# A change to a kernel

A Trainium2 kernel in raw Bass. Each change is traced through the code before it is run; then its result is given, and at the end why.

## The inputs

From the reference program:

~~~python
kernel_name = 'mk_vit_tower_postln_d2_tok_img768_r4_07f5bb'
~~~

The reference program's inputs, by name, type and shape:

~~~text
x: float32 [64, 3, 64, 64]
L0_tok_ln_gamma: float32 [3840]
L0_tok_ln_beta: float32 [3840]
L0_tok_w: float32 [3840, 192]
L0_tok_b: float32 [192]
L0_attn_w_qkv: float32 [576, 192]
L0_attn_w_proj: float32 [192, 192]
L0_attn_b_proj: float32 [192]
L0_ffn_ln1_g: float32 [192]
L0_ffn_ln1_b: float32 [192]
L0_ffn_qkv_w: float32 [192, 576]
L0_ffn_proj_w: float32 [192, 192]
L0_ffn_proj_b: float32 [192]
L0_ffn_ln2_g: float32 [192]
L0_ffn_ln2_b: float32 [192]
L0_ffn_gate_w: float32 [192, 8]
L0_ffn_gate_b: float32 [8]
L0_ffn_w1: float32 [8, 192, 768]
L0_ffn_b1: float32 [8, 768]
L0_ffn_w2: float32 [8, 768, 192]
L0_ffn_b2: float32 [8, 192]
L1_attn_W_in: float32 [192, 768]
L1_attn_conv_w: float32 [384, 1, 4]
L1_attn_conv_b: float32 [384]
L1_attn_W_x: float32 [384, 416]
L1_attn_W_dt: float32 [384, 384]
L1_attn_b_dt: float32 [384]
L1_attn_A_log: float32 [384, 16]
L1_attn_D: float32 [384]
L1_attn_W_out: float32 [384, 192]
L1_ffn_gate_weight: float32 [8, 192]
L1_ffn_gate_bias: float32 [8]
L1_ffn_w1: float32 [8, 128, 192]
L1_ffn_w2: float32 [8, 192, 128]
L1_ffn_w3: float32 [8, 128, 192]
L1_ffn_sw1: float32 [128, 192]
L1_ffn_sw2: float32 [192, 128]
L1_ffn_sw3: float32 [128, 192]
~~~

## The kernel

This version passes the check below. Parts that the changes do not touch are left out, as marked.

~~~python
import concourse.bass as bass
from concourse import mybir
from contextlib import ExitStack
F32 = mybir.dt.float32
BF16 = mybir.dt.bfloat16
ALU = mybir.AluOpType
ACT = mybir.ActivationFunctionType
AX = mybir.AxisListType
IMAGES, CHANNELS, SIDE, PATCH = 64, 3, 64, 16
SEQ = (SIDE // PATCH) ** 2
TOKENS = IMAGES * SEQ
DIM, HEADS = 192, 12
HD = DIM // HEADS
HALF = DIM // 2
HH = HEADS // 2
P = 128
BT = 256
U = BT // P
BLOCKS = TOKENS // BT
# ... lines 20 to 35 left out
C_NEG = C_MASK + 32
C_HEAD = C_NEG + 32
C_TRI = C_HEAD + HH
C_CNT = C_TRI + 64
C_END = C_CNT + PK
# ... lines 41 to 44 left out
        self.sem, self.per = sem, per
    def at(self, i, k):
        return i * self.per + k
# ... lines 48 to 62 left out
def tower(nc, d, out):
    ctx = ExitStack()
    with ctx:
# ... lines 66 to 69 left out
        def signal(name, per=1):
            return Signal(ctx.enter_context(nc.semaphore(name)), per)
        cst = sb("cst", [P, C_END])
        ident = cst[:, C_IDENT:C_IDENT + P]
        mask = cst[:, C_MASK:C_MASK + 32]
        neg = cst[:, C_NEG:C_NEG + 32]
        tri = cst[:, C_TRI:C_TRI + 64].rearrange("p (e f) -> p e f", e=8)
        cnt = cst[0:PR, C_CNT:C_CNT + PK]
# ... lines 78 to 80 left out
        ln12 = sb("ln12", [HALF, 8])
        tokgb = sb("tokgb", [PR, 2, SHIFTS, PK])
        qkv_w = [sb(f"qkv_w{n}", [HALF, 2, 3 * DIM]) for n in range(2)]
        proj_w = [sb(f"proj_w{n}", [HALF, 2, DIM]) for n in range(2)]
        gate0_w = sb("gate0_w", [HALF, 2, EXPERTS])
        w1 = [sb(f"w1_{n}", [HALF, 2, HIDDEN]) for n in range(2)]
# ... lines 87 to 89 left out
        in_w = sb("in_w", [HALF, 2, 2 * INNER])
# ... lines 91 to 94 left out
        gate1_w = sb("gate1_w", [HALF, 2, EXPERTS])
        f1_w = sb("f1_w", [HALF, 2, FFN * INTER])
        f3_w = sb("f3_w", [HALF, 2, FFN * INTER])
# ... lines 98 to 101 left out
        ones = sb("ones", [P, P])
# ... lines 103 to 105 left out
        pick = sb("pick", [HALF, 32], BF16)
        decay = sb("decay", [P, CH, STATE])
        xb = sb("xb", [PR, PK, BT])
        shared = sb("shared", [P, 2 * HH * BT])
        sq = shared[0:PR, 0:PK * BT].rearrange("p (k t) -> p k t", k=PK)
        kx = shared[0:HALF, :].rearrange("p (m h t) -> p m h t", m=2, h=HH)
# ... lines 112 to 120 left out
        hT = sb("hT", [HALF, 2, BT])
        qT = sb("qT", [HALF, 2, BT])
        kT = sb("kT", [HALF, 2, BT])
        vt = sb("vt", [P, U, DIM])
        l1 = sb("l1", [HALF, 2, 2 * BI])
# ... lines 126 to 129 left out
        oT = sb("oT", [HALF, 2, BT])
        h2T = sb("h2T", [HALF, 2, BT])
# ... lines 132 to 140 left out
        h3 = sb("h3", [P, U, DIM])
        h3T = sb("h3T", [HALF, 2, BT])
        h4T = sb("h4T", [HALF, 2, BT])
        LONG = CH * BT
        RAW = SHIFTS * PK * DIM
        long = sb("long", [P, RAW])
        at = [0]
# ... lines 148 to 154 left out
        h4, rb = (part(U * DIM).rearrange("p (u e) -> p u e", u=U) for _ in range(2))
# ... lines 156 to 163 left out
        bcT = sb("bcT", [HALF, BT], BF16)
# ... lines 165 to 169 left out
        fin = sb("fin", [P, U, DIM])
# ... lines 171 to 185 left out
        R = [bank(f"ring{n}") for n in range(3)]
        loads = ["cst", "tok", "rows", "attn1", "attn2", "gate0", "scan", "ffn"]
# ... lines 188 to 193 left out
        tok_mm = signal("tok_mm", 2)
# ... lines 195 to 202 left out
        k_ready = signal("k_ready", 2)
        kx_ready, v_ready = signal("kx_ready", 2), signal("v_ready", 2)
# ... lines 205 to 216 left out
        h3_ready = signal("h3_ready")
# ... lines 218 to 220 left out
        bc_mm, bc_in, bc_out, bc3_ready = signal("bc_mm"), signal("bc_in"), signal("bc_out"), signal("bc3_ready")
        dtp_mm, dtp_ready, dt_mm = signal("dtp_mm"), signal("dtp_ready"), signal("dt_mm")
        abs_done, exp_done, sp_ready = signal("abs_done"), signal("exp_done"), signal("sp_ready")
        t_bc, bcT_ready = signal("t_bc"), signal("bcT_ready")
        delta_ready, du_ready = signal("delta_ready"), signal("du_ready")
        STEPS = STATE // 2 * CH
        bcast_mm = signal("bcast_mm", STATE)
        dA_ready, dbu_ready, scan_ready, hc_ready, y_added = (signal(n, STEPS) for n in (
# ... lines 229 to 234 stand in the diff
        f13_mm, sg_ready, gg_ready, fy_mm, fy_taken = (signal(n, FFN) for n in (
            "f13_mm", "sg_ready", "gg_ready", "fy_mm", "fy_taken"))
        fin_ready, fin_free = signal("fin_ready"), signal("fin_free", 16)
        exp_a, neg_a, tokw_part = signal("exp_a"), signal("neg_a"), signal("tokw_part")
        dve_a, dve_m, dve_s, dve_b = (signal("dve_a", 29), signal("dve_m", 15), signal("dve_s", 19),
                                      signal("dve_b", 30))
        block = ctx.enter_context(nc.Block())
        @block.sync
        def _(sp):
            def load(name, *pairs):
                for dst, src in pairs:
                    sp.dma_start(dst, src).then_inc(ld[name].sem, 16)
            def load_x(i):
# ... lines 248 to 253 stand in the diff
                        if e >= 2:
                            sp.wait_ge(hid_mm.sem, hid_mm.at(i, (e - 1) * HM // 2))
                        elif not first(i):
                            sp.wait_ge(hid_mm.sem, hid_mm.at(i, 0))
                        sp.dma_start(w1[e % 2][:, :, :], d["w1"][e, :, :, :]).then_inc(w1_loaded[e % 2].sem, 16)
                    if e:
                        p = e - 1
                        if p >= 2:
                            sp.wait_ge(y_mm.sem, y_mm.at(i, p - 1))
                        elif not first(i):
                            sp.wait_ge(y_mm.sem, y_mm.at(i, 0))
                        sp.dma_start(w2[p % 2][:, :, :], d["w2"][p, :, :, :]).then_inc(w2_loaded[p % 2].sem, 16)
            sp.sem_inc(fin_free.sem, 16)
            load("cst", (cst[:, :], d["cst"]), (tokgb[:, :, :, :], d["tokgb"]))
            for s in range(SHIFTS):
                load("tok", (wraw[:, s, :, :], d["tok_w"][:, s, :, :]))
            load_x(0)
            load("rows", (rows[:, :], d["rows"].partition_broadcast(P)), (ln12[:, :], d["ln12"]),
                 (cols[:, :, :], d["cols"]), (b1[:, :], d["b1"]))
            load("attn1", (qkv_w[0][:, :, :], d["qkv1"]), (proj_w[0][:, :, :], d["proj1"]))
            load("attn2", (qkv_w[1][:, :, :], d["qkv2"]), (proj_w[1][:, :, :], d["proj2"]))
            load("gate0", (gate0_w[:, :, :], d["gate0"]), (b2[:, :], d["b2"]))
            load("scan", (in_w[:, :, :], d["in_w"]), (x_w[:, :, :], d["x_w"]),
                 (dt_w[:, :, :], d["dt_w"]), (out_w[:, :, :], d["out_w"]))
            load("ffn", (gate1_w[:, :, :], d["gate1"]), (f1_w[:, :, :], d["f1"]), (f3_w[:, :, :], d["f3"]),
                 (f2_w[:, :, :], d["f2"]))
# ... lines 280 to 290 stand in the diff
            def mm(o, l, r, first=True, last=True):
                return nc.tensor.matmul(o, l, r, start=first, stop=last)
            def turn(src, dst, sig):
                for h in range(2):
                    for u in range(U):
                        ins = nc.tensor.transpose(dst[0:HALF, h * BT + u * P:h * BT + (u + 1) * P],
                                                  src[:, u, h * HALF:(h + 1) * HALF], ident)
# ... lines 298 to 300 left out
            loaded("cst", 2)
            loaded("tok", SHIFTS)
            pe.wait_ge(ready.sem, 1)
            for s in range(SHIFTS):
                for k in range(PK):
                    ins = mm(X0[:, 0:DIM], tokgb[:, 1, s, k:k + 1].broadcast_to([PR, P]), wraw[:, s, k, :],
# ... lines 307 to 309 left out
            for k in range(PK):
                ins = mm(X1[:, 0:DIM], ones[0:PR, :], tokw[:, k, 0:DIM], k == 0, k == PK - 1)
            ins.then_inc(colsum_mm.sem, 1)
            for name, n in (("attn1", 2), ("attn2", 2)):
                loaded(name, n)
            def tok(a):
                pe.wait_ge(x_loaded.sem, x_loaded.at(a, 16))
                pe.wait_ge(ready.sem, 2)
                for u in range(U):
                    for k in range(PK):
# ... lines 320 to 325 stand in the diff
                        at = U * (DIM + 1) + u
                        ins = mm(X0[:, at:at + 1], sq[:, k, u * P:(u + 1) * P], cnt[:, k:k + 1],
                                 k == 0, k == PK - 1)
                ins.then_inc(tok_mm.sem, 1)
            def turn_input(n, a):
                pe.wait_ge(h_a.sem, h_a.at(a, n + 1))
                turn((h0, z)[n], X1, t_a)
            def queries_keys(n, a):
                pe.wait_ge(tc_a.sem, tc_a.at(a, 2 * n + 1))
                for part, bank_ in ((0, X0), (1, X1)):
                    for m in range(2):
                        at = part * DIM + m * HALF
                        for kk in range(2):
                            ins = mm(bank_[0:HALF, m * BT:(m + 1) * BT], qkv_w[n][:, kk, at:at + HALF],
# ... lines 340 to 348 left out
            def scores(n, a):
                pe.wait_ge(kx_ready.sem, kx_ready.at(a, n + 1))
                pe.wait_ge(v_ready.sem, v_ready.at(a, n + 1))
                for u, bank_ in ((0, X0), (1, X1)):
                    for g in range(4):
                        at = u * P + 32 * g
                        for m in range(2):
                            ins = mm(bank_[32 * g:32 * g + 32, m * HH * 32:(m + 1) * HH * 32],
                                     qT[:, m, at:at + 32], kx[:, m, :, at:at + 32])
# ... lines 358 to 413 left out
            def expert_out(e, m):
                pe.wait_ge(w2_loaded[e % 2].sem, w2_loaded[e % 2].at(m, 16 * (e // 2 + 1)))
                pe.wait_ge(hid_ready.sem, hid_ready.at(m, (e + 1) * HM // 2))
                if e == 0:
                    pe.wait_ge(acc0_ready.sem, acc0_ready.at(m, 1))
                else:
                    pe.wait_ge(y_taken.sem, y_taken.at(m, e))
                for u in range(U):
                    for k in range(HM):
                        ins = mm(Y[:, u * DIM:(u + 1) * DIM], he[e % 2][:, k, u * P:(u + 1) * P],
                                 w2[e % 2][:, k, :], k == 0, k == HM - 1)
                ins.then_inc(y_mm.sem, 1)
            def turn_h3(m):
                pe.wait_ge(h3_ready.sem, h3_ready.at(m, 1))
                turn(h3, X0, t_h3)
# ... lines 429 to 459 left out
            def turn_bc(m):
                pe.wait_ge(bc3_ready.sem, bc3_ready.at(m, 1))
                for u in range(U):
                    ins = nc.tensor.transpose(Yb[0:HALF, u * P:(u + 1) * P],
# ... lines 464 to 466 left out
            def spread(e, b):
# ... lines 468 to 470 left out
                for part in range(2):
# ... lines 472 to 475 left out
                    for k in range(2):
                        s = part * STATE + 2 * e + k
                        ins = mm(R[(2 * e + part) % 3][:, k * BT:(k + 1) * BT],
                                 pick[:, s:s + 1].broadcast_to([HALF, P]), bcT[:, :])
                    ins.then_inc(bcast_mm.sem, 1)
            def scan_out(b):
                pe.wait_ge(yz_ready.sem, yz_ready.at(b, 1))
                for u in range(U):
                    for c in range(CH):
                        ins = mm(R[1][:, u * DIM:(u + 1) * DIM], yy[:, c, u * P:(u + 1) * P], out_w[:, c, :],
                                 c == 0, c == CH - 1)
                ins.then_inc(out_mm.sem, 1)
            def turn_h4(b):
                pe.wait_ge(h4_ready.sem, h4_ready.at(b, 1))
                turn(h4, R[2], t_h4)
            def gate1(b):
                pe.wait_ge(h4T_ready.sem, h4T_ready.at(b, 1))
                for u in range(U):
                    for kk in range(2):
                        ins = mm(R[0][:, u * 8:u * 8 + 8], h4T[:, kk, u * P:(u + 1) * P], gate1_w[:, kk, :],
                                 kk == 0, kk == 1)
                ins.then_inc(gate1_mm.sem, 1)
            def ffn_in(e, b):
# ... lines 499 to 502 left out
                for at, w in ((0, f1_w), (BT, f3_w)):
                    for kk in range(2):
                        ins = mm(R[(e + 1) % 2][:, at:at + BT], w[:, kk, e * INTER:(e + 1) * INTER],
                                 h4T[:, kk, :], kk == 0, kk == 1)
                ins.then_inc(f13_mm.sem, 1)
            def ffn_out(e, b):
                pe.wait_ge(gg_ready.sem, gg_ready.at(b, e + 1))
                if e:
                    pe.wait_ge(fy_taken.sem, fy_taken.at(b, e))
                for u in range(U):
                    ins = mm(R[2][:, u * DIM:(u + 1) * DIM], gg[e % 2][:, u * P:(u + 1) * P], f2_w[:, e, :])
                ins.then_inc(fy_mm.sem, 1)
# ... lines 515 to 526 stand in the diff
                    turn_input(0, a)
                if b is not None:
                    spread(1, b)
                if m is not None:
                    gate_bias(m)
                    expert_out(0, m)
                if a is not None:
                    queries_keys(0, a)
# ... lines 535 to 540 left out
                if m is not None:
                    expert_out(1, m)
# ... lines 543 to 550 left out
                if m is not None:
                    expert_out(2, m)
# ... lines 553 to 560 left out
                if m is not None:
                    expert_out(3, m)
# ... lines 563 to 570 left out
                if m is not None:
                    expert_out(4, m)
# ... lines 573 to 580 left out
                if m is not None:
                    expert_out(5, m)
                if a is not None:
                    weigh_values(1, a)
                if m is not None:
                    hidden(7, m)
                if a is not None:
                    turn_heads(1, a)
                if b is not None:
                    spread(7, b)
                if m is not None:
# ... lines 592 to 606 stand in the diff
                if b is not None:
                    ffn_in(0, b)
                    ffn_in(1, b)
                    ffn_out(0, b)
                    ffn_in(2, b)
                    ffn_out(1, b)
                    ffn_in(3, b)
                    ffn_out(2, b)
# ... lines 615 to 636 left out
            with pe.Fori(1, BLOCKS - 1) as i:
                step(i + 1, i, i - 1)
            step(None, BLOCKS - 1, BLOCKS - 2)
            step(None, None, BLOCKS - 1)
        @block.scalar
        def _(act):
            act.wait_ge(ld["cst"].sem, 32)
            act.wait_ge(ld["rows"].sem, 64)
            def two(ap):
                return ap.rearrange("p (u e) -> p u e", u=U)
            def two96(bank_):
                return bank_[0:HALF, :].rearrange("p (h t) -> p h t", h=2)
# ... lines 649 to 654 left out
            def squares(a):
                act.wait_ge(x_loaded.sem, x_loaded.at(a, 16))
                act.activation(sq[:, :, :], xb[:, :, :], ACT.Square).then_inc(sq_ready.sem, 1)
# ... lines 658 to 666 left out
            def queries_keys(a):
                act.wait_ge(qk_mm.sem, qk_mm.at(a, 2))
                act.activation(qT[:, :, :], two96(X0), ACT.Copy).then_inc(q_ready.sem, 1)
                act.activation(kT[:, :, :], two96(X1), ACT.Copy).then_inc(k_ready.sem, 1)
            def values(n, a):
                act.wait_ge(v_mm.sem, v_mm.at(a, n + 1))
                act.activation(vt[:, :, :], two(X0[:, 0:U * DIM]), ACT.Copy).then_inc(v_ready.sem, 1)
            def heads_out(a):
                act.wait_ge(pv_mm.sem, pv_mm.at(a, 1))
                act.activation(ot[:, :, :], two(X0[:, 0:U * DIM]), ACT.Copy).then_inc(o_ready.sem, 1)
# ... lines 677 to 697 left out
            def turned_h3(m):
                act.wait_ge(t_h3.sem, t_h3.at(m, 1))
                act.activation(h3T[:, :, :], two96(X0), ACT.Copy).then_inc(h3T_ready.sem, 1)
# ... lines 701 to 737 left out
            def turned_bc(m):
                act.wait_ge(t_bc.sem, t_bc.at(m, 1))
                act.activation(bcT[:, :], Yb[0:HALF, 0:BT], ACT.Copy).then_inc(bcT_ready.sem, 1)
# ... lines 741 to 754 left out
            def turned_h4(b):
                act.wait_ge(t_h4.sem, t_h4.at(b, 1))
                act.activation(h4T[:, :, :], two96(R[2]), ACT.Copy).then_inc(h4T_ready.sem, 1)
            def gate1_tanh(b):
                act.wait_ge(gate1_mm.sem, gate1_mm.at(b, 1))
                act.activation(th[:, :, :], two(R[0][:, 0:16]), ACT.Tanh, scale=0.5).then_inc(th_ready.sem, 1)
            def ffn_silu(e, b):
                act.wait_ge(f13_mm.sem, f13_mm.at(b, e + 1))
# ... lines 763 to 781 stand in the diff
                if m is not None:
                    gelu(1, m)
                if a is not None:
                    turned_h0(a)
                if b is not None:
                    decays(1, b)
                if m is not None:
                    gelu(2, m)
# ... lines 790 to 817 left out
                if a is not None:
                    softmax_exp(a)
                if b is not None:
                    decays(6, b)
                if m is not None:
                    gelu(7, m)
                if a is not None:
# ... lines 825 to 834 stand in the diff
                if b is not None:
                    ffn_silu(0, b)
                    ffn_silu(1, b)
                if m is not None:
                    u_silu(m)
                if b is not None:
                    ffn_silu(2, b)
# ... lines 842 to 847 left out
                if m is not None:
                    bc_exp(m)
                    softplus(m)
                if b is not None:
                    ffn_silu(6, b)
                if m is not None:
                    turned_bc(m)
# ... lines 855 to 861 stand in the diff
                step(i + 1, i, i - 1)
            step(None, BLOCKS - 1, BLOCKS - 2)
            step(None, None, BLOCKS - 1)
        @block.vector
        def _(dve):
            V = nc.vector
            ca, cm, cs, cb = (Chain(dve, s) for s in (dve_a, dve_m, dve_s, dve_b))
            V.memset(ones[:, :], 1.0)
# ... lines 870 to 873 left out
            dve.wait_ge(ld["cst"].sem, 32)
            V.tensor_copy(tokw[:, :, DIM:DIM + 1], cnt.unsqueeze(2))
# ... lines 876 to 879 left out
            dve.wait_ge(ld["tok"].sem, 16 * SHIFTS)
            for s in range(SHIFTS):
                for k in range(PK):
                    gain, w, o = tokgb[:, 0, s, k:k + 1], wraw[:, s, k, :], tokw[:, k, 0:DIM]
                    if s == 0:
                        ins = V.tensor_scalar(o, w, gain, None, ALU.mult)
                    else:
                        ins = V.scalar_tensor_tensor(out=o, in0=w, scalar=gain, in1=o, op0=ALU.mult, op1=ALU.add)
# ... lines 888 to 893 left out
            V.tensor_tensor(tok_bw[:, :], X0[:, 0:DIM], tok_b, ALU.add)
# ... lines 895 to 898 left out
            V.tensor_scalar(decay[:, :, :], decay[:, :, :], -1.0, None, ALU.mult).then_inc(neg_a.sem, 1)
            def norm(i, ch, src, dst, k, var, rs, bufs, done):
# ... lines 901 to 908 left out
                V.tensor_scalar(ve_[:, :], mv_[:, :, 1], EPS, None, ALU.add).then_inc(var.sem, 1)
                dve.wait_ge(rs.sem, rs.at(i, k))
                for u in range(U):
                    ins = V.tensor_scalar(dst[:, u, :], src[:, u, :], mv_[:, u, 0:1], rstd_[:, u:u + 1],
                                          ALU.subtract, ALU.mult)
# ... lines 914 to 918 left out
            def two(ap):
                return ap.rearrange("p (u e) -> p u e", u=U)
            def tok(a):
                ca.start(a)
                dve.wait_ge(tok_mm.sem, tok_mm.at(a, 2))
                sums = X0[:, DIM:2 * (DIM + 1):DIM + 1]
                ca.link(V.tensor_scalar(mv[:, :, 0], sums, -1.0 / PATCH_DIM, None, ALU.mult))
                ca.link(V.tensor_tensor(mv[:, :, 1], mv[:, :, 0], mv[:, :, 0], ALU.mult))
                ca.link(V.scalar_tensor_tensor(out=ve[:, :], in0=X0[:, U * (DIM + 1):U * (DIM + 1) + U], scalar=1.0 / PATCH_DIM,
                                               in1=mv[:, :, 1], op0=ALU.mult, op1=ALU.subtract))
                V.tensor_scalar(ve[:, :], ve[:, :], EPS, None, ALU.add).then_inc(var_a.sem, 1)
                for u in range(U):
                    n = ca.step(V.scalar_tensor_tensor(
                        out=tmp[:, u, :], in0=tok_cs[:, :], scalar=mv[:, u, 0:1],
                        in1=X0[:, u * (DIM + 1):u * (DIM + 1) + DIM], op0=ALU.mult, op1=ALU.add))
                ca.after(n)
                dve.wait_ge(rstd_a.sem, rstd_a.at(a, 1))
                for u in range(U):
                    ins = V.scalar_tensor_tensor(out=h0[:, u, :], in0=tmp[:, u, :], scalar=rstd[:, u:u + 1],
                                                 in1=tok_bw[:, :], op0=ALU.mult, op1=ALU.add)
                ins.then_inc(h_a.sem, 1)
            def qk_l1(a):
                dve.wait_ge(qk_mm.sem, qk_mm.at(a, 1))
                for n, b in ((0, X0), (1, X1)):
                    last = ca.step(V.tensor_reduce(
                        l1[:, :, n * BI:(n + 1) * BI], b[0:HALF, :].rearrange("p (m b n) -> p m b n", m=2, b=BI),
                        AX.X, ALU.add, apply_absolute_value=True))
                ca.after(last)
                ca.link(V.tensor_scalar(l1[:, :, :], l1[:, :, :], 1e-12, None, ALU.max))
                ca.link(V.reciprocal(l1[:, :, :], l1[:, :, :]))
                for n, b, o, sig in ((1, X1, kT, k_ready), (0, X0, qT, q_ready)):
                    for m in range(2):
                        ins = V.tensor_tensor(
                            o[:, m, :].rearrange("p (b n) -> p b n", b=BI),
# ... lines 953 to 958 stand in the diff
                    ins = V.transpose(pbd[r, :, r], pm[r, :, :, :].rearrange("p u h j -> p (u h) j"))
                ins.then_inc(pbd_ready.sem, 1)
            def linear_mask(a):
                dve.wait_ge(s_mm.sem, s_mm.at(a, 1))
                for u, b in ((0, X0), (1, X1)):
                    n = ca.step(V.tensor_tensor(
                        pm[:, u, :, :], b[:, 0:HEADS * 32].rearrange("p (h j) -> p h j", h=HEADS),
                        mask.unsqueeze(1).broadcast_to([P, HEADS, 32]), ALU.mult))
                ca.after(n)
                to_block_diagonal()
            def after_linear(a):
                dve.wait_ge(proj_mm.sem, proj_mm.at(a, 1))
                dve.wait_ge(h0b_ready.sem, h0b_ready.at(a, 1))
                ca.link(V.tensor_tensor(tmp[:, :, :], two(X0[:, 0:U * DIM]), hb[:, :, :], ALU.add))
# ... lines 973 to 975 left out
            def softmax_in(a):
                dve.wait_ge(s_mm.sem, s_mm.at(a, 2))
                for u, b in ((0, X0), (1, X1)):
                    n = ca.step(V.tensor_tensor(
                        pm[:, u, :, :], b[:, 0:HEADS * 32].rearrange("p (h j) -> p h j", h=HEADS),
                        neg.unsqueeze(1).broadcast_to([P, HEADS, 32]), ALU.add))
# ... lines 982 to 984 left out
                V.tensor_tensor(flat, flat, mx[:, :].unsqueeze(2).broadcast_to([P, U * HEADS, 32]),
                                ALU.subtract).then_inc(sm_in.sem, 1)
            def softmax_out(a):
                flat = pm[:, :, :, :].rearrange("p u h j -> p (u h) j")
                dve.wait_ge(sm_out.sem, sm_out.at(a, 1))
                to_block_diagonal()
                ca.link(V.tensor_reduce(mx[:, :], flat, AX.X, ALU.add))
                ca.link(V.reciprocal(mx[:, :], mx[:, :]))
            def heads_out(a):
                dve.wait_ge(pv_mm.sem, pv_mm.at(a, 2))
                V.tensor_tensor(ot[:, :, :].rearrange("p u (h d) -> p (u h) d", h=HEADS),
                                X0[:, 0:U * DIM].rearrange("p (x d) -> p x d", d=HD),
                                mx[:, :].unsqueeze(2).broadcast_to([P, U * HEADS, HD]), ALU.mult
                                ).then_inc(o_ready.sem, 1)
            def after_softmax(a):
                dve.wait_ge(proj_mm.sem, proj_mm.at(a, 2))
                dve.wait_ge(h1b_ready.sem, h1b_ready.at(a, 1))
                V.tensor_tensor(xm[:, :, :], two(X0[:, 0:U * DIM]), hb[:, :, :], ALU.add).then_inc(xm_ready.sem, 1)
# ... lines 1003 to 1005 left out
            def ranks(ch, vals, n, rk_, req_, rank_):
                a = vals.unsqueeze(2).broadcast_to([P, U, n, n])
                b = vals.unsqueeze(3).broadcast_to([P, U, n, n])
                ch.step(V.tensor_tensor(rk_[:, :, 0:n, 0:n], a, b, ALU.is_gt))
                ch.link(V.tensor_tensor(req_[:, :, 0:n, 0:n], a, b, ALU.is_equal))
                ch.link(V.tensor_tensor(req_[:, :, 0:n, 0:n], req_[:, :, 0:n, 0:n],
                                        tri[:, 0:n, 0:n].unsqueeze(1).broadcast_to([P, U, n, n]), ALU.mult))
                ch.link(V.tensor_tensor(rk_[:, :, 0:n, 0:n], rk_[:, :, 0:n, 0:n], req_[:, :, 0:n, 0:n], ALU.add))
                ch.link(V.tensor_reduce(rank_[:, :, 0:n], rk_[:, :, 0:n, 0:n], AX.X, ALU.add))
                ch.link(V.tensor_scalar(rank_[:, :, 0:n], rank_[:, :, 0:n], 1.5, None, ALU.is_lt))
            def over8(ap):
                return ap.broadcast_to([P, U, 8])
            def gate(m):
                cm.start(m)
                dve.wait_ge(gate_mm.sem, gate_mm.at(m, 1))
                cm.link(V.tensor_tensor(lg[:, :, :], two(Y[:, 0:16]), gate0_b.unsqueeze(1).broadcast_to([P, U, 8]),
                                        ALU.add))
# ... lines 1023 to 1026 left out
                cm.link(V.tensor_tensor(cw[:, :, :], ge[:, :, :], rank[:, :, :], ALU.mult))
                cm.link(V.tensor_reduce(g1[:, :, :], cw[:, :, :], AX.X, ALU.add))
                cm.link(V.reciprocal(g1[:, :, :], g1[:, :, :]))
                V.tensor_tensor(cw[:, :, :], cw[:, :, :], over8(g1[:, :, :]), ALU.mult).then_inc(cw_ready.sem, 1)
            def gate_bias(m):
# ... lines 1032 to 1035 left out
                V.tensor_tensor(acc[:, :, :], two(Y[:, 0:U * DIM]), acc[:, :, :], ALU.add
                                ).then_inc(acc0_ready.sem, 1)
            def add_expert(e, m):
# ... lines 1039 to 1043 left out
                for u in range(U):
                    ins = V.scalar_tensor_tensor(out=acc[:, u, :], in0=Y[:, u * DIM:(u + 1) * DIM],
                                                 scalar=cw[:, u, e:e + 1], in1=acc[:, u, :],
                                                 op0=ALU.mult, op1=ALU.add)
                ins.then_inc(y_taken.sem, 1)
            def after_experts(m):
                dve.wait_ge(y_taken.sem, y_taken.at(m, EXPERTS))
                norm(m, cm, acc, h3, 1, var_m, rstd_m, mb, h3_ready)
                cm.end()
            uc4 = uc.rearrange("p c (b n) -> p c b n", b=BI)
            def conv(m):
# ... lines 1055 to 1057 left out
                for k in range(TAPS):
                    for c in range(CH):
# ... lines 1060 to 1062 left out
                        if k == 0:
                            ins = V.tensor_scalar(uc4[:, c, :, :], src, w, None, ALU.mult)
                        else:
                            ins = V.scalar_tensor_tensor(out=uc4[:, c, :, :], in0=src, scalar=w, in1=uc4[:, c, :, :],
                                                         op0=ALU.mult, op1=ALU.add)
# ... lines 1068 to 1071 left out
            def bc_split(m):
                dve.wait_ge(bc_mm.sem, bc_mm.at(m, 1))
                src = two(Y[:, 0:64])
                cs.step(V.tensor_copy(bcf[:, :, STATE:], src[:, :, STATE:]))
                cs.link(V.tensor_reduce(bm[:, :, :], src[:, :, 0:STATE], AX.X, ALU.max))
                V.tensor_tensor(bd[:, :, :], src[:, :, 0:STATE], bm[:, :, :].broadcast_to([P, U, STATE]),
                                ALU.subtract).then_inc(bc_in.sem, 1)
            def bc_parts(m):
                dve.wait_ge(bc_out.sem, bc_out.at(m, 1))
                cs.link(V.tensor_reduce(bm[:, :, :], be[:, :, :], AX.X, ALU.add))
                cs.link(V.reciprocal(bm[:, :, :], bm[:, :, :]))
                cs.link(V.tensor_tensor(bcf[:, :, 0:STATE], be[:, :, :], bm[:, :, :].broadcast_to([P, U, STATE]),
                                        ALU.mult))
# ... lines 1085 to 1089 left out
            def softplus(m):
                dve.wait_ge(sp_ready.sem, sp_ready.at(m, 1))
                V.tensor_tensor(delta[:, :, :], delta[:, :, :], dab[:, :, :], ALU.add).then_inc(delta_ready.sem, 1)
                cs.end()
            def wide(ap):
                return ap.unsqueeze(1).broadcast_to([P, 2, BT])
            def flat2(ap):
                return ap.rearrange("p (k t) -> p k t", k=2)
            def scan_step(n, stage, b):
                sp2, c = divmod(n, CH)
                if stage == 0:
# ... lines 1101 to 1106 left out
                    V.tensor_tensor(flat2(hs[n % SLOTS][:, :]), flat2(R[2 * sp2 % 3][:, :]), wide(du[:, c, :]),
                                    ALU.mult).then_inc(dbu_ready.sem, 1)
                elif stage == 1:
                    dve.wait_ge(dbu_ready.sem, dbu_ready.at(b, n + 1))
                    dve.wait_ge(dA_ready.sem, dA_ready.at(b, n + 1))
                    V.tensor_tensor_scan(hs[n % SLOTS][:, :], dA[n % 3][:, :, :].rearrange("p x n -> p (x n)"),
                                         hs[n % SLOTS][:, :], 0.0, ALU.mult, ALU.add
                                         ).then_inc(scan_ready.sem, 1)
                else:
# ... lines 1116 to 1118 left out
                    V.tensor_tensor(hs[n % SLOTS][:, :], hs[n % SLOTS][:, :], R[(2 * sp2 + 1) % 3][:, :], ALU.mult
                                    ).then_inc(hc_ready.sem, 1)
            def scan_part(e, b):
                for n in range(CH * e, CH * e + CH):
                    scan_step(n, 0, b)
                    if n >= 1:
                        scan_step(n - 1, 1, b)
                    if n >= 2:
                        scan_step(n - 2, 2, b)
                if e == STATE // 2 - 1:
                    scan_step(STEPS - 1, 1, b)
                    scan_step(STEPS - 2, 2, b)
# ... lines 1131 to 1138 stand in the diff
                dve.wait_ge(th_ready.sem, th_ready.at(b, 1))
                cb.link(V.tensor_scalar(sc[:, :, :], th[:, :, :], 0.5, 0.5, ALU.mult, ALU.add))
                cb.link(V.tensor_tensor(sbias[:, :, :], sc[:, :, :], gate1_b.unsqueeze(1).broadcast_to([P, U, 8]),
                                        ALU.add))
                pairs = sbias[:, :, :].rearrange("p u (g k) -> p u g k", k=2)
                cb.link(V.tensor_tensor(gs[:, :, :], pairs[:, :, :, 0], pairs[:, :, :, 1], ALU.add))
                ranks(cb, gs[:, :, :], 4, b_rk, b_req, b_rank)
                cb.link(V.tensor_scalar(gr[:, :, :], b_rank[:, :, 0:4], 1.0, FAR, ALU.subtract, ALU.mult))
                cb.link(V.tensor_tensor(pairs, pairs, gr[:, :, :].unsqueeze(3).broadcast_to([P, U, 4, 2]), ALU.add))
                ranks(cb, sbias[:, :, :], 8, b_rk, b_req, b_rank)
                cb.link(V.tensor_tensor(cw2[:, :, :], sc[:, :, :], b_rank[:, :, :], ALU.mult))
                cb.link(V.tensor_reduce(b_g1[:, :, :], cw2[:, :, :], AX.X, ALU.add))
                cb.link(V.tensor_scalar(b_g1[:, :, :], b_g1[:, :, :], 1e-6, None, ALU.add))
                cb.link(V.reciprocal(b_g1[:, :, :], b_g1[:, :, :]))
                cb.link(V.tensor_tensor(cw2[:, :, :], cw2[:, :, :], over8(b_g1[:, :, :]), ALU.mult))
            def ffn_mul(e, b):
# ... lines 1155 to 1157 left out
                V.tensor_tensor(gg[e % 2][:, :], sg[e % 2][:, :], R[(e + 1) % 2][:, BT:2 * BT], ALU.mult
                                ).then_inc(gg_ready.sem, 1)
            def ffn_add(e, b):
                dve.wait_ge(fy_mm.sem, fy_mm.at(b, e + 1))
                if e == 0:
                    V.tensor_tensor(rb[:, :, :], two(R[2][:, 0:U * DIM]), h4[:, :, :], ALU.add
                                    ).then_inc(fy_taken.sem, 1)
                else:
                    dve.wait_ge(fy_taken.sem, fy_taken.at(b, e))
                    for u in range(U):
                        ins = V.scalar_tensor_tensor(out=rb[:, u, :], in0=R[2][:, u * DIM:(u + 1) * DIM],
                                                     scalar=cw2[:, u, e - 1:e], in1=rb[:, u, :],
                                                     op0=ALU.mult, op1=ALU.add)
                    ins.then_inc(fy_taken.sem, 1)
            def back_end(b):
                dve.wait_ge(fy_taken.sem, fy_taken.at(b, FFN))
                dve.wait_ge(fin_free.sem, fin_free.at(b, 16))
                norm(b, cb, rb, fin, 2, var_b, rstd_b, bb, fin_ready)
                cb.end()
            def step(a, m, b):
                if m is not None:
                    gate(m)
                if b is not None:
                    scan_part(0, b)
                if a is not None:
                    tok(a)
                if m is not None:
                    gate_bias(m)
                if b is not None:
# ... lines 1187 to 1192 stand in the diff
                    scan_part(2, b)
                if a is not None:
                    linear_mask(a)
                if m is not None:
                    add_expert(1, m)
                if b is not None:
                    scan_part(3, b)
                if m is not None:
                    add_expert(2, m)
                if a is not None:
                    after_linear(a)
                if b is not None:
# ... lines 1205 to 1220 stand in the diff
                    heads_out(a)
                if b is not None:
                    scan_part(7, b)
                if m is not None:
# ... lines 1225 to 1236 stand in the diff
                if b is not None:
                    ffn_mul(0, b)
                    ffn_mul(1, b)
                    ffn_add(0, b)
                    ffn_mul(2, b)
                    ffn_add(1, b)
                    ffn_mul(3, b)
                    ffn_add(2, b)
# ... lines 1245 to 1267 left out
            with dve.Fori(1, BLOCKS - 1) as i:
                step(i + 1, i, i - 1)
            step(None, BLOCKS - 1, BLOCKS - 2)
            step(None, None, BLOCKS - 1)
        @block.gpsimd
        def _(pool):
            G = nc.gpsimd
            pool.wait_ge(ready.sem, 1)
            pool.wait_ge(ld["rows"].sem, 64)
            pool.wait_ge(ld["cst"].sem, 32)
            def power(var, rs, src, dst, k, i):
                pool.wait_ge(var.sem, var.at(i, k))
                G.tensor_tensor(dst[:, :], src[:, :], half_neg[:, :], ALU.pow).then_inc(rs.sem, 1)
            def power_a(k, a):
                power(var_a, rstd_a, ve, rstd, k, a)
            def power_m(m):
                power(var_m, rstd_m, vem, rstdm, 1, m)
            def power_b(k, b):
                power(var_b, rstd_b, veb, rstdb, k, b)
            def add_bias(src, sig, k, row, dst, done, i):
# ... lines 1288 to 1301 stand in the diff
                pool.wait_ge(xm_ready.sem, xm_ready.at(i, 1))
                G.tensor_tensor(acc[:, :, :], h1[:, :, :], xm[:, :, :], ALU.add).then_inc(hx_ready.sem, 1)
            def step_times_u(i):
                pool.wait_ge(delta_ready.sem, delta_ready.at(i, 1))
                pool.wait_ge(u_ready.sem, u_ready.at(i, 1))
                G.tensor_tensor(du[:, :, :], delta[:, :, :], uu[:, :, :], ALU.mult).then_inc(du_ready.sem, 1)
            def add_states(e, i):
                for c in range(CH):
# ... lines 1310 to 1312 left out
                    if e:
                        pool.wait_ge(y_added.sem, y_added.at(i, n - CH + 1))
                        G.tensor_tensor(a, a, b, ALU.add).then_inc(pair_added.sem, 1)
                        pool.wait_ge(pair_added.sem, pair_added.at(i, n - CH + 1))
                        G.tensor_tensor(yy[:, c, :], yy[:, c, :], a, ALU.add).then_inc(y_added.sem, 1)
                    else:
                        G.tensor_tensor(yy[:, c, :], a, b, ALU.add).then_inc(y_added.sem, 1)
            def gate_y(i):
                pool.wait_ge(y_added.sem, y_added.at(i, STEPS))
# ... lines 1322 to 1327 stand in the diff
                    power_a(1, a)
# ... lines 1329 to 1337 stand in the diff
                    power_a(2, a)
                    power_a(3, a)
                    add_bias(h1, h1_ready, 1, proj2_b, hb, h1b_ready, a)
# ... lines 1341 to 1359 stand in the diff
            step(0, None, None)
            step(1, 0, None)
            with pool.Fori(1, BLOCKS - 1) as i:
                step(i + 1, i, i - 1)
            step(None, BLOCKS - 1, BLOCKS - 2)
            step(None, None, BLOCKS - 1)
def laid_out(x, weights):
    import numpy as np
    def halves(w):
        return w.reshape(2, HALF, -1).transpose(1, 0, 2)
# ... lines 1370 to 1380 left out
    px = px.reshape(BLOCKS, BI, PK, PR, SEQ).transpose(0, 3, 2, 1, 4).reshape(BLOCKS, PR, PK * BT)
# ... lines 1382 to 1386 left out
    at = rows.reshape(SHIFTS, PK, PR).transpose(2, 0, 1)
    def patch(v):
        return np.pad(v, ((0, 1),) + ((0, 0),) * (v.ndim - 1))[at]
    cst = np.zeros((P, C_END), np.float32)
    p = np.arange(P)[:, None]
    cst[:, C_IDENT:C_IDENT + P] = np.eye(P)
    same = (p % 32) // SEQ == np.arange(32) // SEQ
    cst[:, C_MASK:C_MASK + 32] = same
    cst[:, C_NEG:C_NEG + 32] = np.where(same, 0.0, -FAR)
    cst[:, C_HEAD:C_HEAD + HH] = p // HD == np.arange(HH)
    cst[:, C_TRI:C_TRI + 64] = (np.arange(8) < np.arange(8)[:, None]).reshape(1, 64)
    cst[0:PR, C_CNT:C_CNT + PK] = (at < PATCH_DIM).sum(1)
    cols = np.concatenate([w["L1_attn_conv_w"].reshape(INNER, TAPS), w["L1_attn_conv_b"][:, None],
                           w["L1_attn_b_dt"][:, None], w["L1_attn_A_log"]], 1)
    ln12 = np.concatenate([w["L0_ffn_" + n].reshape(2, HALF).T for n in ("ln1_g", "ln1_b", "ln2_g", "ln2_b")], 1)
# ... lines 1402 to 1404 left out
    return {
        "x": px, "cst": cst,
# ... lines 1407 to 1415 left out
        "w1": w["L0_ffn_w1"].reshape(EXPERTS, 2, HALF, HIDDEN).transpose(0, 2, 1, 3),
# ... lines 1417 to 1423 left out
def kernel(**inputs):
# ... lines 1425 to 1435 left out
    out = nc.dram_tensor("out", (BLOCKS, U, P, DIM), F32, kind="ExternalOutput").ap()
# ... lines 1437 to 1439 left out
~~~

## The check

Each version is built for the chip and then run in the instruction-level simulator with its race detector on. The run must end, and the outputs must be finite and agree with the reference within bounds. A version can fail by a data race, a semaphore race, a deadlock, NaN or inf, wrong values, a read of memory that it has not written, or a refusal by the build. The simulator fills memory that was never written with NaN and refuses most reads of bytes that still belong to an earlier tile.

## Change 1, to the kernel above

~~~diff
--- before.py
+++ after.py
@@ -229,6 +229,7 @@
             "dA_ready", "dbu_ready", "scan_ready", "hc_ready", "y_added"))
         pair_added = signal("pair_added", STEPS - CH)
         yz_ready, out_mm, h3_used = signal("yz_ready"), signal("out_mm"), signal("h3_used")
+        kept = signal("kept")
         var_b, rstd_b = signal("var_b", 2), signal("rstd_b", 2)
         h4_ready, t_h4, h4T_ready = signal("h4_ready"), signal("t_h4"), signal("h4T_ready")
         gate1_mm, th_ready = signal("gate1_mm"), signal("th_ready")
@@ -248,6 +249,13 @@
                 sp.dma_start(xb[:, :, :].rearrange("p k t -> p (k t)"),
                              d["x"][bass.ds(i, 1), :, :].rearrange("a p n -> (a p) n")
                              ).then_inc(x_loaded.sem, 16)
+            def store(b):
+                sp.wait_ge(fin_ready.sem, fin_ready.at(b, 1))
+                sp.dma_start(out[bass.ds(b, 1), :, :, :].rearrange("a u p e -> (a p) u e"), fin[:, :, :]
+                              ).then_inc(fin_free.sem, 16)
+            def next_pixels(i):
+                sp.wait_ge(tok_mm.sem, tok_mm.at(i, 2))
+                load_x(i + 1)
             def load_experts(i):
                 for e in range(EXPERTS + 1):
                     if e < EXPERTS:
@@ -280,11 +288,15 @@
             sp.wait_ge(tok_mm.sem, tok_mm.at(0, 2))
             load_x(1)
             load_experts(0)
-            with sp.Fori(1, BLOCKS - 1) as i:
-                sp.wait_ge(tok_mm.sem, tok_mm.at(i, 2))
-                load_x(i + 1)
+            next_pixels(1)
+            load_experts(1)
+            with sp.Fori(2, BLOCKS - 1) as i:
+                next_pixels(i)
                 load_experts(i)
+                store(i - 2)
             load_experts(BLOCKS - 1)
+            for b in range(BLOCKS - 3, BLOCKS):
+                store(b)
             sp.wait_ge(fin_free.sem, fin_free.at(BLOCKS, 16))
         @block.tensor
         def _(pe):
@@ -320,6 +332,7 @@
                         ins = mm(X0[:, u * (DIM + 1):(u + 1) * (DIM + 1)], xb[:, k, u * P:(u + 1) * P],
                                  tokw[:, k, :], k == 0, k == PK - 1)
                 ins.then_inc(tok_mm.sem, 1)
+            def tok_squares(a):
                 pe.wait_ge(sq_ready.sem, sq_ready.at(a, 1))
                 for u in range(U):
                     for k in range(PK):
@@ -515,12 +528,15 @@
             def step(a, m, b):
                 if m is not None:
                     turn_z2(m)
+                if a is not None:
+                    tok(a)
+                if m is not None:
                     hidden(0, m)
                     gate(m)
                 if b is not None:
                     spread(0, b)
                 if a is not None:
-                    tok(a)
+                    tok_squares(a)
                 if m is not None:
                     hidden(1, m)
                 if a is not None:
@@ -592,15 +608,14 @@
                     expert_out(6, m)
                 if a is not None:
                     project(1, a)
+                if m is not None:
+                    expert_out(7, m)
                 if b is not None:
                     scan_out(b)
                 if m is not None:
-                    expert_out(7, m)
+                    turn_h3(m)
                 if b is not None:
                     turn_h4(b)
-                if m is not None:
-                    turn_h3(m)
-                if b is not None:
                     gate1(b)
                 if m is not None:
                     xz(m)
@@ -763,19 +778,15 @@
                 if e >= 2:
                     act.wait_ge(gg_ready.sem, gg_ready.at(b, e - 1))
                 act.activation(sg[e % 2][:, :], R[(e + 1) % 2][:, 0:BT], ACT.Silu).then_inc(sg_ready.sem, 1)
-            def store(b):
-                act.wait_ge(fin_ready.sem, fin_ready.at(b, 1))
-                act.dma_start(out[bass.ds(b, 1), :, :, :].rearrange("a u p e -> (a p) u e"), fin[:, :, :]
-                              ).then_inc(fin_free.sem, 16)
             act.activation(decay[:, :, :], cols[:, :, TAPS + 2:], ACT.Exp).then_inc(exp_a.sem, 1)
             act.wait_ge(neg_a.sem, 1)
             def step(a, m, b):
                 if m is not None:
                     turned_z2(m)
+                if a is not None:
+                    squares(a)
+                if m is not None:
                     gelu(0, m)
-                if a is not None:
-                    squares(a)
-                if m is not None:
                     gate_exp(m)
                 if b is not None:
                     decays(0, b)
@@ -825,10 +836,10 @@
                     turned_heads(1, a)
                 if b is not None:
                     decays(7, b)
+                if m is not None:
+                    turned_h3(m)
+                if b is not None:
                     turned_h4(b)
-                if m is not None:
-                    turned_h3(m)
-                if b is not None:
                     gate1_tanh(b)
                 if m is not None:
                     xz(m)
@@ -855,7 +866,6 @@
                 if b is not None:
                     ffn_silu(7, b)
                     ffn_silu(8, b)
-                    store(b)
             step(0, None, None)
             step(1, 0, None)
             with act.Fori(1, BLOCKS - 1) as i:
@@ -953,6 +963,12 @@
                             b[0:HALF, m * BT:(m + 1) * BT].rearrange("p (b n) -> p b n", b=BI),
                             l1[:, m, n * BI:(n + 1) * BI].unsqueeze(2).broadcast_to([HALF, BI, SEQ]), ALU.mult)
                     ins.then_inc(sig.sem, 1)
+            def spread_keys(n, a):
+                dve.wait_ge(k_ready.sem, k_ready.at(a, n + 1))
+                for h in range(HH):
+                    ins = V.tensor_scalar(kx[:, :, h, :], kT[:, :, :], cst[0:HALF, C_HEAD + h:C_HEAD + h + 1],
+                                          None, ALU.mult)
+                ins.then_inc(kx_ready.sem, 1)
             def to_block_diagonal():
                 for g in range(4):
                     r = slice(32 * g, 32 * g + 32)
@@ -1131,8 +1147,9 @@
                     scan_step(STEPS - 1, 2, b)
             def after_scan(b):
                 cb.start(b)
+                dve.wait_ge(kept.sem, kept.at(b, 1))
                 dve.wait_ge(out_mm.sem, out_mm.at(b, 1))
-                V.tensor_tensor(rb[:, :, :], two(R[1][:, 0:U * DIM]), h3[:, :, :], ALU.add).then_inc(h3_used.sem, 1)
+                V.tensor_tensor(rb[:, :, :], two(R[1][:, 0:U * DIM]), rb[:, :, :], ALU.add).then_inc(h3_used.sem, 1)
                 dve.wait_ge(h3_used.sem, h3_used.at(b, 1))
                 norm(b, cb, rb, h4, 1, var_b, rstd_b, bb, h4_ready)
             def gate1(b):
@@ -1187,6 +1204,7 @@
                     scan_part(1, b)
                 if a is not None:
                     qk_l1(a)
+                    spread_keys(0, a)
                 if m is not None:
                     add_expert(0, m)
                 if b is not None:
@@ -1205,16 +1223,17 @@
                     scan_part(4, b)
                 if m is not None:
                     add_expert(3, m)
+                if a is not None:
+                    spread_keys(1, a)
                 if b is not None:
                     scan_part(5, b)
                 if m is not None:
                     add_expert(4, m)
                 if a is not None:
                     softmax_in(a)
+                    softmax_out(a)
                 if b is not None:
                     scan_part(6, b)
-                if a is not None:
-                    softmax_out(a)
                 if m is not None:
                     add_expert(5, m)
                 if a is not None:
@@ -1225,12 +1244,11 @@
                     add_expert(6, m)
                 if a is not None:
                     after_softmax(a)
-                if b is not None:
-                    after_scan(b)
                 if m is not None:
                     add_expert(7, m)
                     after_experts(m)
                 if b is not None:
+                    after_scan(b)
                     gate1(b)
                 if m is not None:
                     conv(m)
@@ -1288,14 +1306,10 @@
                 pool.wait_ge(sig.sem, sig.at(i, k))
                 G.tensor_tensor(dst[:, :, :], src[:, :, :], row.unsqueeze(1).broadcast_to([P, U, DIM]), ALU.add
                                 ).then_inc(done.sem, 1)
-            def spread_keys(n, i):
-                pool.wait_ge(k_ready.sem, k_ready.at(i, n + 1))
-                G.tensor_tensor(kx[:, :, 0, :], kT[:, :, :],
-                                cst[0:HALF, C_HEAD:C_HEAD + 1].unsqueeze(2).broadcast_to([HALF, 2, BT]), ALU.mult)
-                for h in range(1, HH):
-                    ins = G.tensor_scalar(kx[:, :, h, :], kT[:, :, :], cst[0:HALF, C_HEAD + h:C_HEAD + h + 1],
-                                          None, ALU.mult)
-                ins.then_inc(kx_ready.sem, 1)
+            def keep_residual(b):
+                pool.wait_ge(h3_ready.sem, h3_ready.at(b, 1))
+                G.tensor_tensor(rb[:, :, :], h3[:, :, :], ones[:, 0:1].unsqueeze(2).broadcast_to([P, U, DIM]),
+                                ALU.mult).then_inc(kept.sem, 1)
             def sum_residuals(i):
                 if not first(i):
                     pool.wait_ge(h3_ready.sem, h3_ready.at(i, 0))
@@ -1322,6 +1336,8 @@
                 pool.wait_ge(z_ready.sem, z_ready.at(i, 1))
                 G.tensor_tensor(yy[:, :, :], yy[:, :, :], sz[:, :, :], ALU.mult).then_inc(yz_ready.sem, 1)
             def step(a, m, b):
+                if b is not None:
+                    keep_residual(b)
                 if m is not None:
                     sum_residuals(m)
                 if a is not None:
@@ -1329,9 +1345,6 @@
                     add_bias(h0, h_a, 1, proj1_b, hb, h0b_ready, a)
                 if b is not None:
                     add_states(0, b)
-                if a is not None:
-                    spread_keys(0, a)
-                if b is not None:
                     add_states(1, b)
                     add_states(2, b)
                 if a is not None:
@@ -1341,19 +1354,17 @@
                 if b is not None:
                     add_states(3, b)
                     add_states(4, b)
-                if a is not None:
-                    spread_keys(1, a)
-                if b is not None:
                     add_states(5, b)
                     add_states(6, b)
                     add_states(7, b)
                     gate_y(b)
                 if a is not None:
                     power_a(4, a)
+                if m is not None:
+                    power_m(m)
                 if b is not None:
                     power_b(1, b)
                 if m is not None:
-                    power_m(m)
                     step_times_u(m)
                 if b is not None:
                     power_b(2, b)
~~~

### Trace

1. The hunks, in order.
 - New semaphore `kept`, one per block.
 - SP gains `store` and `next_pixels`. The SP loop becomes `Fori(2, BLOCKS - 1)` with peeled trips. Touches `fin`, `fin_free`, `fin_ready`, `xb`.
 - PE: `tok` is split. `tok(a)` runs right after `turn_z2(m)`; `tok_squares(a)` stays late. Touches X0, `sq`, `tok_mm`.
 - PE tail: `expert_out(7)`, `scan_out`, `turn_h3`, `turn_h4`. Touches Y, R[1], X0, R[2].
 - ACT: `store` removed, `squares` earlier, `turned_h3` before `turned_h4`.
 - DVE: gains `spread_keys` (`kT` to `kx`). `after_scan` adds `rb` in place of `h3` and waits `kept`. `softmax_out` runs before `scan_part(6)`, and `after_scan` after `after_experts`.
 - Pool: loses `spread_keys`, gains `keep_residual` (`h3` to `rb`) at the head of the step. `power_m` moves before `power_b(1)`.

2. SP counts. TOKENS = 64*16 = 1024, BT = 256, so BLOCKS = 4. SP runs load_x(0), load_x(1), experts 0, `next_pixels(1)` (`tok_mm` >= 4, then load_x(2)) and experts 1. The single trip i=2 does `tok_mm` >= 6, load_x(3), experts 2, store(0). Then come experts 3 and stores 1, 2, 3. Each block is loaded and stored once. `fin_free` starts at 16 and ends at 80, which is `at(4,16)`.

3. Can the late stores deadlock? `back_end(1)` needs `fin_free` 32, that is store(0). SP issues it after load_experts(2), whose last wait is `y_mm.at(2, 6)`, reached in step(3,2,1) at `expert_out(5, 2)`, ahead of `back_end(1)`. `back_end(2)` needs 48, that is store(1), issued after experts 3, whose last wait is `y_mm.at(3, 6)`. No expert waits on `back_end(2)`. `back_end(3)` needs 64; store(2) waits only for `fin_ready` 3. Closed. Only one store is in flight at a time, since the next `fin_ready` follows the previous `fin_free`, so no wait is met by mixed DMA increments.

4. PE `tok(a)` early. `xb` may be reloaded only at `tok_mm.at(i, 2)`, raised by `tok_squares`, after ACT has squared `xb` (`sq_ready`). That holds. X0 was used by `turn_h3` of the step before, read by ACT's `turned_h3`; the wait that tells PE of that read is in `xz`, whose body is left out. `turn_z2`'s bank is left out too. If it were X0, the earlier `tok` would lose the ordering that `hidden(0, m)` could give. That cannot be decided here and does not carry the verdict.

5. `squares(a)` writes `sq`, which shares bytes with `kx`. Does it run over `scores(1, a-1)`? ACT ran `softmax_exp(a-1)` earlier, behind `sm_in`, which DVE raises after `s_mm.at(a-1, 2)`. The PE reads of `kx` are therefore complete. Closed.

6. `spread_keys` on DVE. Operands: `kT` fp32 on 96 partitions, a pointer scalar from `cst`, output in SBUF, all at start partition 0. This is legal. For n=0 the wait is `k_ready` >= 2a+1, raised by DVE's own `qk_l1` earlier in its queue; that wait also covers the same-engine read-after-write, for which the Trainium skill (VectorE) says the drain is not enough. For n=1 it is 2a+2, raised by ACT after `qk_mm.at(a, 2)`. PE issues that matmul after `scores(0, a)`, and matmuls complete in order, so the first `kx` has been read and DVE may overwrite it. ACT's rewrite of `kT` follows the same path, after `kx_ready`. Closed.

7. `softmax_out(a)` before `scan_part(6, b)`: is there a cycle? It needs `sm_out` from ACT's `softmax_exp`, which precedes `decays(6, b)`. The scan work ACT needs up to `decays(5, b)` lies in `scan_part(5)`, with three `dA` slots. `add_expert(4, m)` is already issued on DVE, so PE's `expert_out(5, m)` can go. No cycle shows in the printed lines.

8. Tail order. DVE: `after_experts(m)`, then `after_scan(b)`. Pool: `gate_y(b)`, `power_a(4)`, `power_m(m)`, `power_b(1, b)`, in the same order as the variances appear. PE: `scan_out(b)`, `turn_h3(m)`, `turn_h4(b)`. ACT: `turned_h3`, `turned_h4`. The queues agree. X0 is free for `turn_h3`, since DVE read `project(1, a)` in `after_softmax` before raising `h3_ready`. Because `after_experts(m)` now overwrites `h3` before `after_scan(b)`, the residual has to be saved first, which is the purpose of `keep_residual`.

9. `keep_residual(b)`, operands and the `h3` side. `ones[:, 0:1].unsqueeze(2)` is [P,1,1] broadcast to [P,2,192]; it is SBUF, and Pool waited on `ready`. `h3` of block b is complete at `h3_ready.at(b, 1)`. The later overwrite of `h3` by DVE comes behind `acc` work that builds on `hx_ready`, raised by Pool after `keep_residual`. The read side closes.

10. `keep_residual(b)`, the `rb` side. `rb` is one buffer: `h4, rb = (part(U * DIM)...)`. Who else touches it? `back_end(b-1)` calls `norm(b, cb, rb, fin, 2, var_b, rstd_b, bb, fin_ready)`. Inside, DVE raises `var`, waits `rs.at(i, k)`, and only then executes `V.tensor_scalar(dst[:, u, :], src[:, u, :], ...)` for u = 0, 1. So `rb` is read after Pool's reciprocal root.

11. Is that read ordered before Pool's write? Take step(2,1,0) followed by step(3,2,1). In step(2,1,0), DVE issues `after_experts(1)`, which raises `h3_ready` to 2; later `ffn_add` writes `rb` and `back_end(0)` runs. Pool ends that step with `power_b(2, 0)`, which waits `var_b` >= 2 and raises `rstd_b` to 2. Pool then enters step(3,2,1), whose first act is `keep_residual(1)`:
 `pool.wait_ge(h3_ready.sem, h3_ready.at(b, 1))`, a wait for 2, met since before `back_end(0)` began. It then writes all of `rb`.

12. Could another wait order them? `rstd_b` runs from Pool to DVE, so it releases the DVE read and does not hold Pool. A wait on `fin_ready` would order them, but Pool has none here. `sum_residuals(m)` comes after `keep_residual` in the new step. The last Pool call of the step is `power_b(2, b)`, and the next step follows directly. The `kept` wait on DVE protects only the later `after_scan(1)`.

13. So both engines are released at the same moment: DVE by `rstd_b` to read `rb` into `fin`, and Pool to write block 1's `h3` over the same `rb` bytes. Nothing orders the two. The pair recurs for `keep_residual(2)` against `back_end(1)` and for `keep_residual(3)` against `back_end(2)`. `keep_residual(0)` is safe, because no `back_end` precedes it.

14. Weighing. The `rb` conflict between DVE's final normalisation and Pool's copy exists on every schedule from step(3,2,1) on, and it rests wholly on printed lines. If it went unreported it might spoil `fin`, but the race detector meets the access itself. The unseen `turn_z2` bank would at most add another race. The store schedule, the key spreading and the queue orders close. The forecast is a data race on `rb`.

Verdict before the run: it fails with a data race (chance of passing: 4 in 100).

### Result

The version failed with a data race.

~~~text
RaceCondition: Single-core race (core 0)
READ(long) without proper synchronization with prior op WRITE(long) which is Pool instruction #79, but this READ is only synchronized with Pool instructions through #78.
Prior Instruction I-5241 :  PL TensorTensor wait:S[h3_ready]>=R[Pool_Pool___fori_5235_i_snap_5238] out=[dt.float32@long_set+7040:[[7680, 128], [1, 384]]] in=[dt.float32@h3_set:[[384, 128], [1, 384]], dt.float32@ones_set:[[128, 128], [0, 2], [0, 192]]] op=AluOpType.mult  update:S[kept]++1
Current Instruction I-4456 : DVE TensorScalarPtr wait:S[rstd_b]>=R[DVE_tmp_4453] out=[dt.float32@fin_set:[[384, 128], [1, 192]]] in=[dt.float32@long_set+7040:[[7680, 128], [1, 192]], dt.float32@mvb_set:[[4, 128], [1, 1]], dt.float32@rstdb_set:[[2, 128], [1, 1]]] op0=AluOpType.subtract reverse0=False op1=AluOpType.mult reverse1=False apply_transpose=False is_tensor_scalar_addr=False is_scalar_tensor_tensor=False is_tensor_tensor_scan=False negate_second_output=False 
~~~

## Trying a fix

Steps 10 to 13 found it: Pool's I-5241 (#79) is `keep_residual` writing `rb` at `long`+7040, and DVE's I-4456 is `back_end` reading it, synchronized only through #78. Pool must wait for the previous block's `fin_ready`, which follows every DVE use of `rb`.

~~~diff
--- before.py
+++ after.py
@@ -1308,4 +1308,6 @@
                                 ).then_inc(done.sem, 1)
             def keep_residual(b):
+                if not first(b):
+                    pool.wait_ge(fin_ready.sem, fin_ready.at(b, 0))
                 pool.wait_ge(h3_ready.sem, h3_ready.at(b, 1))
                 G.tensor_tensor(rb[:, :, :], h3[:, :, :], ones[:, 0:1].unsqueeze(2).broadcast_to([P, U, DIM]),
~~~

`fin_ready.at(b, 0)` is reached when `back_end(b - 1)` has read `rb`, so the copy follows it. No cycle shows: Pool has already issued `power_b(2, b - 1)`, and the store that frees `fin` waits on nothing in the new step. The next `fin_ready` increment follows `kept`, hence this wait. The remaining risk is a race in left-out lines that the first fault hid, such as an alias of `rb` in `long`. Chance of passing: 87 in 100.

The patched version passed the check.

The run confirms that the `rb` race is gone and that no further fault shows in the simulator; the patched version was not run on a chip. The wait cures the fault and keeps the whole change. It gives up the overlap of Pool's next step, `sum_residuals` included, with the end of the previous `back_end`. A separate buffer for the saved residual would be another place to mend, if space allows. That `norm` raises `fin_ready` after its last read rests on left-out lines.

## Why change 1 failed

The deciding rule is the Trainium skill's (architecture overview): engines run in parallel and are ordered only by semaphores. A semaphore that Pool raises for DVE releases DVE and does not hold Pool.

Before change 1 the printed lines show no Pool write of `rb`. `after_scan` read `h3` and wrote `rb` on DVE's own queue. By the same rule a chip could be harmed too: `fin` could take the next block's `h3` (not run).

The trace in hindsight. Steps 10 to 13 decided it and hold; step 12 also named the wait that the patch adds.

Step 4 left the bank of `turn_z2` open. The patched version keeps the same early `tok` and ran without a race, so the simulator found no fault there. Steps 7 and 9 lean on left-out lines, for `softmax_exp` and the use of `hx_ready`. The patched version keeps both orders, with `keep_residual` still ahead of `sum_residuals`, and the run showed neither a deadlock nor a race on `h3`.

To carry over. When a pipelined kernel has another engine write a reused buffer, check that the write is ordered, by a direct wait or through a chain of waits, after the previous block's last use of the buffer; a wait for source data that was raised before that last use, or a semaphore this engine itself raises to release that reader, does not do it.
